# A change to a kernel

A Trainium2 kernel in Tile for eight cores. Each change is traced through the code before it is run; then its result is given, and at the end why.

## The inputs

From the reference program:

~~~python
kernel_name = 'mk_conv_seq_d2_conv_nhwc768_r2_0c302d'
~~~

The reference program's inputs, by name, type and shape, before any split over the cores:

~~~text
x: bfloat16 [4, 45, 90, 384]
L0_conv_w1: bfloat16 [2, 8, 48, 48]
L0_conv_b1: bfloat16 [2, 8, 48]
L0_conv_w2: bfloat16 [2, 8, 48, 48]
L0_conv_b2: bfloat16 [2, 8, 48]
L1_conv_w1: bfloat16 [2, 8, 48, 48]
L1_conv_b1: bfloat16 [2, 8, 48]
L1_conv_w2: bfloat16 [2, 8, 48, 48]
L1_conv_b2: bfloat16 [2, 8, 48]
~~~

## The kernel

This version passes the check below.

~~~python
import numpy as np
import ml_dtypes
import concourse.bass as bass
from concourse import mybir
from concourse.replica_groups import (
    CoreAddress,
    get_dma_mask_from_physical,
    logical_to_physical_core_id,
)
BF = mybir.dt.bfloat16
F32 = mybir.dt.float32
ALU = mybir.AluOpType
ACT = mybir.ActivationFunctionType
B, H, W, C = 4, 45, 90, 384
CB = 48
KW = 23
KWP = 24
NH = 12
HS = 6
LAM = 0.01
CORES = 8
def input_shard_spec():
    ax = ("core_a", "core_b", "hbm")
    spec = {}
    for layer in ("L0", "L1"):
        spec[f"{layer}_conv_w1"] = (None, ax, None, None)
        spec[f"{layer}_conv_w2"] = (None, ax, None, None)
        spec[f"{layer}_conv_b1"] = (None, ax, None)
        spec[f"{layer}_conv_b2"] = (None, ax, None)
    return spec
def row0(img):
    return -3 if img == B - 1 else 0
def _constants():
    cols = {}
    parts = []
    at = 0
    def add(name, m):
        nonlocal at
        m = np.asarray(m, np.float64)
        full = np.zeros((128, m.shape[1]))
        full[: m.shape[0]] = m
        cols[name] = (at, m.shape[0], m.shape[1])
        parts.append(full)
        at += m.shape[1]
    w = np.arange(W)[:, None]
    k = np.arange(KWP)[None, :]
    ang = 2 * np.pi * w * k / W
    live = (k < KW).astype(float)
    add("fw", np.concatenate([np.cos(ang) * live, -np.sin(ang) * live], 1) / np.sqrt(W))
    h = np.arange(H)
    kh = np.arange(H) - 22
    th = 2 * np.pi * np.outer(h, kh) / H
    c, s = np.cos(th) / np.sqrt(H), np.sin(th) / np.sqrt(H)
    bhr = np.zeros((2, H, 2, 2, H))
    bhi = np.zeros((2, H, 2, 2, H))
    for b in range(2):
        bhr[b, :, b, 0], bhr[b, :, b, 1] = c, -s
        bhi[b, :, b, 0], bhi[b, :, b, 1] = s, c
    add("bhr", bhr.reshape(2 * H, 4 * H))
    add("bhi", bhi.reshape(2 * H, 4 * H))
    early = at
    for name, r0 in (("fi0", 0), ("fi3", -3)):
        m = np.zeros((2, H, CORES, 2, HS))
        for r in range(CORES):
            for i in range(HS):
                hh = r0 + r * HS + i
                if 0 <= hh < H:
                    t = 2 * np.pi * kh * hh / H
                    cc, ss = np.cos(t) / np.sqrt(H), np.sin(t) / np.sqrt(H)
                    m[0, :, r, 0, i], m[1, :, r, 0, i] = cc, -ss
                    m[0, :, r, 1, i], m[1, :, r, 1, i] = ss, cc
        add(name, m.reshape(2 * H, CORES * 2 * HS))
    kk = np.arange(KW)
    amp = np.where(kk == 0, 1.0, 2.0) / np.sqrt(W)
    t = 2 * np.pi * np.outer(kk, np.arange(W)) / W
    fin = np.zeros((KW, 4, 4, 2, W))
    for j in range(4):
        fin[:, j, j, 0] = amp[:, None] * np.cos(t)
        fin[:, j, j, 1] = -amp[:, None] * np.sin(t)
    add("fin", fin.reshape(4 * KW, 8 * W))
    add("eye", np.eye(96))
    ind = np.zeros((4, 2 * H))
    ind[0, :H] = 1
    ind[1, H:] = 1
    add("ind", ind)
    table = np.concatenate(parts, 1).astype(np.float32).astype(ml_dtypes.bfloat16)
    return table, cols, early
def kernel(tc, ins, outs):
    nc = tc.nc
    x, out = ins["x"], outs[0]
    table, cols, early = _constants()
    ncol = table.shape[1]
    table_d = nc.inline_tensor(table, name="dft_tables")
    pid = nc.sync.partition_id()
    with (
        tc.sbuf_pool(name="const", bufs=1) as cp,
        tc.sbuf_pool(name="big", bufs=1) as bp,
        tc.sbuf_pool(name="work", bufs=2) as wp,
        tc.psum_pool(name="ps", bufs=4) as pp,
    ):
        cst = cp.tile([128, ncol], BF, name="cst")
        nc.scalar.dma_start(out=cst[:, 0:early], in_=table_d[:, 0:early])
        xw = []
        for p in range(2):
            t = bp.tile([W, 2, H, CB], BF, name=f"xw{p}")
            xw.append(t)
            for b in range(2):
                nc.sync.dma_start(
                    out=t[:, b],
                    in_=x[2 * p + b].rearrange("h w c -> w h c")[:, :, bass.ds(pid * CB, CB)],
                )
        nc.scalar.dma_start(out=cst[:, early:], in_=table_d[:, early:])
        def cc(name):
            a, rows, n = cols[name]
            return cst[0:rows, a : a + n]
        NW = 9
        W10, W10N, W20, W1R, W1I, W1IN, W2R, W2I, SP = range(NW)
        wst = cp.tile([96, NW, 96], BF, name="wst")
        nc.gpsimd.memset(wst[:], 0.0)
        for par in range(2):
            sl = slice(par * CB, (par + 1) * CB)
            e = nc.scalar if par == 0 else nc.gpsimd
            e.dma_start(out=wst[sl, W10, sl], in_=ins["L0_conv_w1"][0, 0])
            e.dma_start(out=wst[sl, W20, sl], in_=ins["L0_conv_w2"][0, 0])
            e.dma_start(out=wst[sl, W1R : W1I + 1, sl], in_=ins["L1_conv_w1"].rearrange("r n i o -> i (r n) o"))
            e.dma_start(out=wst[sl, W2R : W2I + 1, sl], in_=ins["L1_conv_w2"].rearrange("r n i o -> i (r n) o"))
        nc.gpsimd.tensor_scalar(wst[:, W10N], wst[:, W10], -1.0, None, ALU.mult)
        nc.gpsimd.tensor_scalar(wst[:, W20], wst[:, W20], 0.5, None, ALU.mult)
        nc.gpsimd.tensor_scalar(wst[:, W1IN], wst[:, W1I], -1.0, None, ALU.mult)
        brow = cp.tile([4, 2, CB], BF, name="brow")
        b2row = cp.tile([2, 8, CB], BF, name="b2row")
        for par in range(2):
            nc.sync.dma_start(out=brow[0:1, par], in_=ins["L0_conv_b1"][0, 0:1])
            nc.sync.dma_start(out=brow[1:2, par], in_=ins["L0_conv_b2"][0, 0:1])
            nc.sync.dma_start(out=brow[2:4, par], in_=ins["L1_conv_b1"][:, 0])
        nc.sync.dma_start(out=b2row[:, 0], in_=ins["L1_conv_b2"][:, 0])
        nc.gpsimd.tensor_copy(out=b2row[:, 1], in_=b2row[:, 0])
        nc.gpsimd.tensor_copy(out=b2row[:, 2:4], in_=b2row[:, 0:2])
        nc.gpsimd.tensor_copy(out=b2row[:, 4:8], in_=b2row[:, 0:4])
        pb = pp.tile([96, 1024], F32, name="pb", tag="ps")
        nc.tensor.matmul(pb[:, 0:4], lhsT=brow[:].rearrange("r a c -> r (a c)"), rhs=cc("eye")[0:4, 0:4], start=True, stop=True)
        bt = cp.tile([96, 6], F32, name="bt")
        nc.vector.tensor_copy(out=bt[:, 0:4], in_=pb[:, 0:4])
        bhi = cp.tile([96, 1], F32, name="bhi")
        blo = cp.tile([96, 1], F32, name="blo")
        nc.vector.tensor_scalar(bhi[:], bt[:, 1:2], 0.5, 0.5 * LAM, ALU.mult, ALU.add)
        nc.vector.tensor_scalar(blo[:], bt[:, 1:2], 0.5, -0.5 * LAM, ALU.mult, ALU.add)
        Vs = [bp.tile([92, CORES, 2, HS, NH], BF, name=f"V{i}") for i in range(B)]
        recv = [[bp.tile([W, HS, C], BF, name=f"rc{i}_{r}") for r in range(1, CORES)] for i in range(B)]
        xrs = []
        xf = x.rearrange("b h w c -> (b h) w c")
        for i in range(B):
            t = bp.tile([W, HS, C], BF, name=f"xr{i}")
            xrs.append(t)
            nc.sync.dma_start(
                out=t[:],
                in_=xf[bass.ds(pid * HS + (i * H + row0(i)), HS)].rearrange("h w c -> w h c"),
            )
        shared = [v[:] for v in Vs] + [t[:] for ts in recv for t in ts]
        with tc.collective(replica_groups=[list(range(CORES))], shared_outs=shared, sems=B + B * 7) as col:
            a2a = col.sems[:B]
            gat = [col.sems[B + 7 * i : B + 7 * i + 7] for i in range(B)]
            def front(p):
                z = bp.tile([2 * H, 2 * KWP, CB], BF, name="z", tag="z", bufs=1)
                xt = xw[p][:].rearrange("w b h c -> w (b h) c")
                for g in range(3):
                    ps = pp.tile([128, 2, 512], F32, name="psA", tag="ps")
                    for i in range(16):
                        nc.tensor.matmul(
                            ps[0:90, i // 8, (i % 8) * 48 : (i % 8) * 48 + 48],
                            lhsT=xt[:, :, 16 * g + i], rhs=cc("fw"), start=True, stop=True,
                        )
                    src = ps[0:90, :, 0:384].rearrange("p a (c k) -> p a c k", k=48)
                    dst = z[:, :, 16 * g : 16 * g + 16].rearrange("p k (a c) -> p a c k", a=2)
                    if g == 1:
                        nc.scalar.copy(out=dst, in_=src)
                    else:
                        nc.vector.tensor_copy(out=dst, in_=src)
                pq = wp.tile([96, 4, NH, H], BF, name="pq", tag="pq")
                for g in range(3):
                    ps = pp.tile([128, 2, 512], F32, name="psB", tag="ps")
                    for i in range(4):
                        kwh = 4 * g + i
                        o = ps[0:96, i // 2, (i % 2) * 180 : (i % 2) * 180 + 180]
                        for ri, nm in ((0, "bhr"), (1, "bhi")):
                            nc.tensor.matmul(
                                o, lhsT=z[:, ri * KWP + 2 * kwh : ri * KWP + 2 * kwh + 2, :].rearrange("p k c -> p (k c)"),
                                rhs=cc(nm), start=ri == 0, stop=ri == 1,
                            )
                    for a in range(2):
                        src = ps[0:96, a, 0:360].rearrange("p (k q h) -> p k q h", k=2, q=4)
                        dst = pq[:, :, 4 * g + 2 * a : 4 * g + 2 * a + 2, :].rearrange("p q k h -> p k q h")
                        if a == 0:
                            nc.scalar.copy(out=dst, in_=src)
                        else:
                            nc.vector.tensor_copy(out=dst, in_=src)
                return pq
            def mid(pq, b, img):
                P = pq[:, 2 * b].rearrange("p k h -> p (k h)")
                Q = pq[:, 2 * b + 1].rearrange("p k h -> p (k h)")
                def halves(ps, terms):
                    for n, (wi, src) in enumerate(terms):
                        for a in range(2):
                            nc.tensor.matmul(
                                ps[0:96, a, 0:270], lhsT=wst[:, wi], rhs=src[:, a * 270 : a * 270 + 270],
                                start=n == 0, stop=n == len(terms) - 1,
                            )
                hid = bp.tile([96, 540], BF, name="hid", tag="hid", bufs=1)
                ps = pp.tile([128, 2, 512], F32, name="ps1", tag="ps")
                halves(ps, [(W10, P), (W10N, Q)])
                nc.scalar.activation(out=hid[:].rearrange("p (a n) -> p a n", a=2), in_=ps[0:96, :, 0:270], func=ACT.Relu, bias=bt[:, 0:1])
                ps = pp.tile([128, 2, 512], F32, name="ps2", tag="ps")
                halves(ps, [(W20, hid[:])])
                t0 = wp.tile([96, 540], BF, name="t0", tag="t0")
                tm = bp.tile([96, 540], BF, name="tm", tag="tm", bufs=1)
                tmv = tm[:].rearrange("p (a n) -> p a n", a=2)
                nc.vector.tensor_scalar(tmv, ps[0:96, :, 0:270], bhi[:], 0.0, ALU.add, ALU.min)
                nc.vector.scalar_tensor_tensor(
                    t0[:].rearrange("p (a n) -> p a n", a=2), ps[0:96, :, 0:270], blo[:], tmv, ALU.add, ALU.max
                )
                sy = wp.tile([CB, H], BF, name="sy", tag="sy")
                nc.vector.tensor_tensor(sy[:], t0[0:CB, 0:H], t0[0:CB, 0:H][:, ::-1], ALU.add)
                nc.vector.tensor_copy(out=t0[0:CB, 0:H], in_=sy[:])
                o1 = wp.tile([96, NH, 3, H], BF, name="o1", tag="o1")
                for q, terms in (
                    (2, [(W1R, Q), (W1I, P), (W1I, t0[:])]),
                    (1, [(W1R, P), (W1IN, Q), (W1R, t0[:])]),
                ):
                    ps = pp.tile([128, 2, 512], F32, name="ps3", tag="ps")
                    halves(ps, terms)
                    nc.scalar.activation(
                        out=o1[:, :, q].rearrange("p (a k) h -> p a k h", a=2),
                        in_=ps[0:96, :, 0:270].rearrange("p a (k h) -> p a k h", h=H),
                        func=ACT.Relu, bias=bt[:, 1 + q : 2 + q],
                    )
                nc.gpsimd.tensor_scalar(o1[:, :, 0], o1[:, :, 2], -1.0, None, ALU.mult)
                s = bp.tile([2 * H, KWP, CB], BF, name="s", tag="s", bufs=1)
                for g in range(3):
                    ps = pp.tile([128, 2, 512], F32, name="ps4", tag="ps")
                    for i in range(4):
                        kwh = 4 * g + i
                        cs = slice(i * 96, i * 96 + 96)
                        la = o1[:, kwh, 1:3].rearrange("p q h -> p (q h)")
                        lb = o1[:, kwh, 0:2].rearrange("p q h -> p (q h)")
                        for a in range(2):
                            nc.tensor.matmul(ps[0:90, a, cs], lhsT=la, rhs=wst[:, W2R], start=i == 0, stop=False)
                        for a in range(2):
                            nc.tensor.matmul(ps[0:90, a, cs], lhsT=lb, rhs=wst[:, W2I], start=False, stop=False)
                        nc.tensor.matmul(ps[0:H, 1, cs], lhsT=t0[:, kwh * H : kwh * H + H], rhs=cc("eye"), start=False, stop=False)
                    for a in range(2):
                        nc.tensor.matmul(ps[0:90, a, 0:384], lhsT=cc("ind")[0:2], rhs=b2row[:].rearrange("r k c -> r (k c)"), start=False, stop=True)
                    cl = bp.tile([2 * H, 384], BF, name="cl", tag="cl", bufs=1)
                    nc.vector.tensor_scalar(cl[:], ps[0:90, 0, 0:384], -LAM, LAM, ALU.max, ALU.min)
                    nc.vector.tensor_tensor(
                        s[:, 8 * g : 8 * g + 8, :].rearrange("p k c -> p (k c)"), ps[0:90, 1, 0:384], cl[:], ALU.subtract
                    )
                U = wp.tile([92, CORES, 2, HS, NH], BF, name="U", tag="U")
                fi = cc("fi3" if img == B - 1 else "fi0")
                sv = s[:, 0:KW, :].rearrange("p k (j q) -> p (k j) q", j=4)
                uo = U[:].rearrange("p r i h q -> p (r i h) q")
                for g in range(2):
                    ps = pp.tile([128, 2, 512], F32, name="ps5", tag="ps")
                    nb = 2 if g == 0 else 1
                    for i in range(4 * nb):
                        nc.tensor.matmul(ps[0:92, i // 4, (i % 4) * 96 : (i % 4) * 96 + 96], lhsT=sv[:, :, 8 * g + i], rhs=fi, start=True, stop=True)
                    nc.scalar.copy(
                        out=uo[:, :, 8 * g : 8 * g + 4 * nb].rearrange("p n (a q) -> p a q n", a=nb),
                        in_=ps[0:92, 0:nb, 0:384].rearrange("p a (q n) -> p a q n", n=96),
                    )
                V = Vs[img]
                inc = col.remote_dma_broadcast_einops(
                    V[:].rearrange("p r i h q -> p r (i h q)"), U[:].rearrange("p r i h q -> p r (i h q)"),
                    remote_sem=a2a[img], rearrange="R p S f -> S p R f",
                )
                col.wait_inc(a2a[img], inc, acquire=[V[:]])
            def back(img):
                V, xr = Vs[img], xrs[img]
                fin = xr
                fm = cc("fin").rearrange("p (j i w) -> p j i w", j=4, i=2)
                for g in range(3):
                    ps = pp.tile([128, 2, 512], F32, name="ps6", tag="ps")
                    for j in range(4):
                        for i in range(2):
                            for a in range(2):
                                o = ps[0:90, a, 0:384].rearrange("p (r j q) -> p r j q", r=CORES, j=4)[:, :, j]
                                nc.tensor.matmul(o, lhsT=fm[:, j, i], rhs=V[:, :, i, 2 * g + a], start=j == 0 and i == 0, stop=False)
                    for a in range(2):
                        nc.tensor.matmul(ps[0:90, a, 0:384], lhsT=cc("eye")[0:90, 0:90], rhs=xr[:, 2 * g + a], start=False, stop=True)
                    if g == 1:
                        nc.vector.tensor_copy(out=fin[:, 2 * g : 2 * g + 2], in_=ps[0:90, :, 0:384])
                    else:
                        nc.scalar.copy(out=fin[:, 2 * g : 2 * g + 2], in_=ps[0:90, :, 0:384])
                for arm in tc.SwitchCoreId([mybir.EngineType.Pool], n=128):
                    r = arm.logical % CORES
                    base = arm.logical - r
                    root = logical_to_physical_core_id(base, 0)
                    if r:
                        addr = CoreAddress.from_physical(root)
                        col.remote_dma(
                            recv[img][r - 1][:], fin[:], remote_sem=gat[img][r - 1],
                            dma_engine_mask=get_dma_mask_from_physical(arm.pa.phys, root), pid=addr.pnc, routing_id=addr.rid,
                        )
                    else:
                        for q in range(1, CORES):
                            m = get_dma_mask_from_physical(logical_to_physical_core_id(base + q, 0), root)
                            col.wait_inc(gat[img][q - 1], m.bit_count(), acquire=[recv[img][q - 1][:]])
                for r in range(CORES):
                    src = fin if r == 0 else recv[img][r - 1]
                    h0 = row0(img) + r * HS
                    lo, hi = max(h0, 0), min(h0 + HS, H)
                    nc.sync.dma_start(
                        out=out[img, lo:hi].rearrange("h w c -> w h c"), in_=src[:, lo - h0 : hi - h0], cond=pid == 0
                    )
            pq0 = front(0)
            mid(pq0, 0, 0)
            mid(pq0, 1, 1)
            back(0)
            pq1 = front(1)
            back(1)
            mid(pq1, 0, 2)
            mid(pq1, 1, 3)
            back(2)
            back(3)
~~~

## The check

Each version is built for the chip and then run in the instruction-level simulator with its race detector on. The run must end, and the outputs must be finite and agree with the reference within bounds. A version can fail by a data race, a semaphore race, a deadlock, NaN or inf, wrong values, a read of memory that it has not written, or a refusal by the build. The simulator fills memory that was never written with NaN and refuses most reads of bytes that still belong to an earlier tile. Tile gives a tile its slot at its first write; tiles of one tag take their slots in the order in which the code first writes them, while other ready work may be reordered; a deadlock over slots is found when the kernel is built.

## Change 1, to the kernel above

~~~diff
--- before.py
+++ after.py
@@ -16,6 +16,7 @@
 KW = 23
 KWP = 24
 NH = 12
+KP = 32
 HS = 6
 LAM = 0.01
 CORES = 8
@@ -73,16 +74,16 @@
     kk = np.arange(KW)
     amp = np.where(kk == 0, 1.0, 2.0) / np.sqrt(W)
     t = 2 * np.pi * np.outer(kk, np.arange(W)) / W
-    fin = np.zeros((KW, 4, 4, 2, W))
-    for j in range(4):
-        fin[:, j, j, 0] = amp[:, None] * np.cos(t)
-        fin[:, j, j, 1] = -amp[:, None] * np.sin(t)
-    add("fin", fin.reshape(4 * KW, 8 * W))
+    fin = np.zeros((2, KP, 2, 2, W))
+    for j in range(2):
+        fin[0, :KW, j, j] = amp[:, None] * np.cos(t)
+        fin[1, :KW, j, j] = -amp[:, None] * np.sin(t)
+    add("fin", fin.reshape(128, 2 * W))
     add("eye", np.eye(96))
-    ind = np.zeros((4, 2 * H))
-    ind[0, :H] = 1
-    ind[1, H:] = 1
-    add("ind", ind)
+    one = np.zeros((2, NH, 3, H))
+    one[0, :, 1] = 1
+    one[1, :, 2] = 1
+    add("one", one.reshape(2, NH * 3 * H))
     table = np.concatenate(parts, 1).astype(np.float32).astype(ml_dtypes.bfloat16)
     return table, cols, early
 def kernel(tc, ins, outs):
@@ -98,25 +99,32 @@
         tc.sbuf_pool(name="work", bufs=2) as wp,
         tc.psum_pool(name="ps", bufs=4) as pp,
     ):
-        cst = cp.tile([128, ncol], BF, name="cst")
+        main = cols["one"][0]
+        cst = cp.tile([128, main], BF, name="cst")
         nc.scalar.dma_start(out=cst[:, 0:early], in_=table_d[:, 0:early])
         xw = []
         for p in range(2):
-            t = bp.tile([W, 2, H, CB], BF, name=f"xw{p}")
+            t = bp.tile([W, 128, CB], BF, name=f"xw{p}")
             xw.append(t)
+            nc.vector.memset(t[:, 2 * H :, :], 0.0)
             for b in range(2):
                 nc.sync.dma_start(
-                    out=t[:, b],
+                    out=t[:, b * H : b * H + H],
                     in_=x[2 * p + b].rearrange("h w c -> w h c")[:, :, bass.ds(pid * CB, CB)],
                 )
-        nc.scalar.dma_start(out=cst[:, early:], in_=table_d[:, early:])
+        nc.scalar.dma_start(out=cst[:, early:], in_=table_d[:, early:main])
         def cc(name):
             a, rows, n = cols[name]
             return cst[0:rows, a : a + n]
-        NW = 9
-        W10, W10N, W20, W1R, W1I, W1IN, W2R, W2I, SP = range(NW)
-        wst = cp.tile([96, NW, 96], BF, name="wst")
+        NW = 8
+        W10, W10N, W20, W1R, W1I, W1IN, W2R, W2I = range(NW)
+        wst = cp.tile([98, NW, 96], BF, name="wst")
         nc.gpsimd.memset(wst[:], 0.0)
+        o1s = [bp.tile([98, NH, 3, H], BF, name=f"o1_{i}") for i in range(2)]
+        for t in o1s:
+            nc.scalar.dma_start(
+                out=t[96:98].rearrange("r k q h -> r (k q h)"), in_=table_d[0:2, main : main + NH * 3 * H]
+            )
         for par in range(2):
             sl = slice(par * CB, (par + 1) * CB)
             e = nc.scalar if par == 0 else nc.gpsimd
@@ -124,29 +132,34 @@
             e.dma_start(out=wst[sl, W20, sl], in_=ins["L0_conv_w2"][0, 0])
             e.dma_start(out=wst[sl, W1R : W1I + 1, sl], in_=ins["L1_conv_w1"].rearrange("r n i o -> i (r n) o"))
             e.dma_start(out=wst[sl, W2R : W2I + 1, sl], in_=ins["L1_conv_w2"].rearrange("r n i o -> i (r n) o"))
-        nc.gpsimd.tensor_scalar(wst[:, W10N], wst[:, W10], -1.0, None, ALU.mult)
-        nc.gpsimd.tensor_scalar(wst[:, W20], wst[:, W20], 0.5, None, ALU.mult)
-        nc.gpsimd.tensor_scalar(wst[:, W1IN], wst[:, W1I], -1.0, None, ALU.mult)
         brow = cp.tile([4, 2, CB], BF, name="brow")
-        b2row = cp.tile([2, 8, CB], BF, name="b2row")
         for par in range(2):
+            sl = slice(par * CB, (par + 1) * CB)
+            nc.sync.dma_start(out=wst[96:98, W2R, sl], in_=ins["L1_conv_b2"][:, 0])
             nc.sync.dma_start(out=brow[0:1, par], in_=ins["L0_conv_b1"][0, 0:1])
             nc.sync.dma_start(out=brow[1:2, par], in_=ins["L0_conv_b2"][0, 0:1])
             nc.sync.dma_start(out=brow[2:4, par], in_=ins["L1_conv_b1"][:, 0])
-        nc.sync.dma_start(out=b2row[:, 0], in_=ins["L1_conv_b2"][:, 0])
-        nc.gpsimd.tensor_copy(out=b2row[:, 1], in_=b2row[:, 0])
-        nc.gpsimd.tensor_copy(out=b2row[:, 2:4], in_=b2row[:, 0:2])
-        nc.gpsimd.tensor_copy(out=b2row[:, 4:8], in_=b2row[:, 0:4])
-        pb = pp.tile([96, 1024], F32, name="pb", tag="ps")
-        nc.tensor.matmul(pb[:, 0:4], lhsT=brow[:].rearrange("r a c -> r (a c)"), rhs=cc("eye")[0:4, 0:4], start=True, stop=True)
-        bt = cp.tile([96, 6], F32, name="bt")
-        nc.vector.tensor_copy(out=bt[:, 0:4], in_=pb[:, 0:4])
+        nc.gpsimd.tensor_scalar(wst[0:96, W10N], wst[0:96, W10], -1.0, None, ALU.mult)
+        nc.gpsimd.tensor_scalar(wst[0:96, W20], wst[0:96, W20], 0.5, None, ALU.mult)
+        nc.gpsimd.tensor_scalar(wst[0:96, W1IN], wst[0:96, W1I], -1.0, None, ALU.mult)
+        pb = pp.tile([128, 2, 512], F32, name="pb", tag="ps")
+        nc.tensor.matmul(pb[0:96, 0, 0:4], lhsT=brow[:].rearrange("r a c -> r (a c)"), rhs=cc("eye")[0:4, 0:4], start=True, stop=True)
+        bt = cp.tile([96, 4], F32, name="bt")
         bhi = cp.tile([96, 1], F32, name="bhi")
         blo = cp.tile([96, 1], F32, name="blo")
-        nc.vector.tensor_scalar(bhi[:], bt[:, 1:2], 0.5, 0.5 * LAM, ALU.mult, ALU.add)
-        nc.vector.tensor_scalar(blo[:], bt[:, 1:2], 0.5, -0.5 * LAM, ALU.mult, ALU.add)
-        Vs = [bp.tile([92, CORES, 2, HS, NH], BF, name=f"V{i}") for i in range(B)]
-        recv = [[bp.tile([W, HS, C], BF, name=f"rc{i}_{r}") for r in range(1, CORES)] for i in range(B)]
+        def biases():
+            nc.vector.tensor_copy(out=bt[:], in_=pb[0:96, 0, 0:4])
+            nc.vector.tensor_scalar(bhi[:], bt[:, 1:2], 0.5, 0.5 * LAM, ALU.mult, ALU.add)
+            nc.vector.tensor_scalar(blo[:], bt[:, 1:2], 0.5, -0.5 * LAM, ALU.mult, ALU.add)
+        ss = [bp.tile([2 * H, 2, KP, 24], BF, name=f"s{i}") for i in range(2)]
+        t0s = [bp.tile([96, NH, 2 * H], BF, name=f"t0_{i}") for i in range(2)]
+        for t in t0s:
+            nc.gpsimd.memset(t[:], 0.0)
+        for t in ss:
+            nc.gpsimd.memset(t[:, :, KW:], 0.0)
+        Vs = [bp.tile([128, 2, CORES, HS * NH], BF, name=f"V{i}") for i in range(B)]
+        recv = [[bp.tile([W, HS, C], BF, name=f"rc{i}_{r}") for r in range(1, CORES)] for i in range(B - 1)]
+        recv.append(recv[0])
         xrs = []
         xf = x.rearrange("b h w c -> (b h) w c")
         for i in range(B):
@@ -156,140 +169,171 @@
                 out=t[:],
                 in_=xf[bass.ds(pid * HS + (i * H + row0(i)), HS)].rearrange("h w c -> w h c"),
             )
-        shared = [v[:] for v in Vs] + [t[:] for ts in recv for t in ts]
+        shared = [v[:] for v in Vs] + [t[:] for ts in recv[: B - 1] for t in ts]
         with tc.collective(replica_groups=[list(range(CORES))], shared_outs=shared, sems=B + B * 7) as col:
             a2a = col.sems[:B]
             gat = [col.sems[B + 7 * i : B + 7 * i + 7] for i in range(B)]
-            def front(p):
-                z = bp.tile([2 * H, 2 * KWP, CB], BF, name="z", tag="z", bufs=1)
-                xt = xw[p][:].rearrange("w b h c -> w (b h) c")
+            zs = {}
+            def bank(name):
+                return pp.tile([128, 2, 512], F32, name=name, tag="ps")
+            def wdft(p):
+                z = wp.tile([2 * H, 2 * KWP, CB], BF, name="z", tag="z", bufs=1)
+                zs[p] = z
+                xt = xw[p][:]
                 for g in range(3):
-                    ps = pp.tile([128, 2, 512], F32, name="psA", tag="ps")
+                    ps = bank("psA")
                     for i in range(16):
                         nc.tensor.matmul(
-                            ps[0:90, i // 8, (i % 8) * 48 : (i % 8) * 48 + 48],
+                            ps[:, i // 8, (i % 8) * 48 : (i % 8) * 48 + 48],
                             lhsT=xt[:, :, 16 * g + i], rhs=cc("fw"), start=True, stop=True,
                         )
                     src = ps[0:90, :, 0:384].rearrange("p a (c k) -> p a c k", k=48)
                     dst = z[:, :, 16 * g : 16 * g + 16].rearrange("p k (a c) -> p a c k", a=2)
                     if g == 1:
+                        nc.vector.tensor_copy(out=dst, in_=src)
+                    else:
+                        nc.scalar.copy(out=dst, in_=src)
+                    yield
+            def mid(img):
+                p, b = img // 2, img % 2
+                z = zs[p]
+                pq = wp.tile([96, 2, NH, H], BF, name="pq", tag="pq")
+                for g in range(2):
+                    ps = bank("psB")
+                    nb = 2 if g == 0 else 1
+                    for i in range(4 * nb):
+                        kwh = 8 * g + i
+                        o = ps[0:96, i // 4, 0:360].rearrange("p (q k h) -> p k q h", q=2, k=4)[:, i % 4]
+                        for ri, nm in ((0, "bhr"), (1, "bhi")):
+                            nc.tensor.matmul(
+                                o, lhsT=z[:, ri * KWP + 2 * kwh : ri * KWP + 2 * kwh + 2, :].rearrange("p k c -> p (k c)"),
+                                rhs=cc(nm)[:, b * 90 : b * 90 + 90].rearrange("p (q h) -> p q h", q=2), start=ri == 0, stop=ri == 1,
+                            )
+                    src = ps[0:96, 0:nb, 0:360].rearrange("p a (q n) -> p a q n", q=2)
+                    dst = pq[:, :, 8 * g : 8 * g + 4 * nb].rearrange("p q (a k) h -> p a q (k h)", a=nb)
+                    if g == 0:
                         nc.scalar.copy(out=dst, in_=src)
                     else:
                         nc.vector.tensor_copy(out=dst, in_=src)
-                pq = wp.tile([96, 4, NH, H], BF, name="pq", tag="pq")
-                for g in range(3):
-                    ps = pp.tile([128, 2, 512], F32, name="psB", tag="ps")
-                    for i in range(4):
-                        kwh = 4 * g + i
-                        o = ps[0:96, i // 2, (i % 2) * 180 : (i % 2) * 180 + 180]
-                        for ri, nm in ((0, "bhr"), (1, "bhi")):
-                            nc.tensor.matmul(
-                                o, lhsT=z[:, ri * KWP + 2 * kwh : ri * KWP + 2 * kwh + 2, :].rearrange("p k c -> p (k c)"),
-                                rhs=cc(nm), start=ri == 0, stop=ri == 1,
-                            )
-                    for a in range(2):
-                        src = ps[0:96, a, 0:360].rearrange("p (k q h) -> p k q h", k=2, q=4)
-                        dst = pq[:, :, 4 * g + 2 * a : 4 * g + 2 * a + 2, :].rearrange("p q k h -> p k q h")
-                        if a == 0:
-                            nc.scalar.copy(out=dst, in_=src)
-                        else:
-                            nc.vector.tensor_copy(out=dst, in_=src)
-                return pq
-            def mid(pq, b, img):
-                P = pq[:, 2 * b].rearrange("p k h -> p (k h)")
-                Q = pq[:, 2 * b + 1].rearrange("p k h -> p (k h)")
+                    yield
+                P = pq[:, 0].rearrange("p k h -> p (k h)")
+                Q = pq[:, 1].rearrange("p k h -> p (k h)")
                 def halves(ps, terms):
                     for n, (wi, src) in enumerate(terms):
                         for a in range(2):
                             nc.tensor.matmul(
-                                ps[0:96, a, 0:270], lhsT=wst[:, wi], rhs=src[:, a * 270 : a * 270 + 270],
+                                ps[0:96, a, 0:270], lhsT=wst[0:96, wi], rhs=src[:, a * 270 : a * 270 + 270],
                                 start=n == 0, stop=n == len(terms) - 1,
                             )
-                hid = bp.tile([96, 540], BF, name="hid", tag="hid", bufs=1)
-                ps = pp.tile([128, 2, 512], F32, name="ps1", tag="ps")
+                hid = wp.tile([96, 540], BF, name="hid", tag="hid")
+                ps = bank("ps1")
                 halves(ps, [(W10, P), (W10N, Q)])
                 nc.scalar.activation(out=hid[:].rearrange("p (a n) -> p a n", a=2), in_=ps[0:96, :, 0:270], func=ACT.Relu, bias=bt[:, 0:1])
-                ps = pp.tile([128, 2, 512], F32, name="ps2", tag="ps")
+                yield
+                ps = bank("ps2")
                 halves(ps, [(W20, hid[:])])
-                t0 = wp.tile([96, 540], BF, name="t0", tag="t0")
-                tm = bp.tile([96, 540], BF, name="tm", tag="tm", bufs=1)
+                t0 = t0s[b]
+                tm = wp.tile([96, 540], BF, name="tm", tag="tm")
                 tmv = tm[:].rearrange("p (a n) -> p a n", a=2)
                 nc.vector.tensor_scalar(tmv, ps[0:96, :, 0:270], bhi[:], 0.0, ALU.add, ALU.min)
-                nc.vector.scalar_tensor_tensor(
-                    t0[:].rearrange("p (a n) -> p a n", a=2), ps[0:96, :, 0:270], blo[:], tmv, ALU.add, ALU.max
-                )
+                for a in range(2):
+                    nc.vector.scalar_tensor_tensor(
+                        t0[:, 6 * a : 6 * a + 6, 0:H], ps[0:96, a, 0:270].rearrange("p (k h) -> p k h", h=H), blo[:],
+                        tm[:, 270 * a : 270 * a + 270].rearrange("p (k h) -> p k h", h=H), ALU.add, ALU.max,
+                    )
                 sy = wp.tile([CB, H], BF, name="sy", tag="sy")
-                nc.vector.tensor_tensor(sy[:], t0[0:CB, 0:H], t0[0:CB, 0:H][:, ::-1], ALU.add)
-                nc.vector.tensor_copy(out=t0[0:CB, 0:H], in_=sy[:])
-                o1 = wp.tile([96, NH, 3, H], BF, name="o1", tag="o1")
+                nc.vector.tensor_tensor(sy[:], t0[0:CB, 0, 0:H], t0[0:CB, 0, 0:H][:, ::-1], ALU.add)
+                nc.vector.tensor_copy(out=t0[0:CB, 0, 0:H], in_=sy[:])
+                X = wp.tile([96, NH, H], BF, name="X", tag="X")
+                nc.vector.tensor_tensor(X[:], pq[:, 0], t0[:, :, 0:H], ALU.add)
+                yield
+                Xf = X[:].rearrange("p k h -> p (k h)")
+                o1 = o1s[b]
                 for q, terms in (
-                    (2, [(W1R, Q), (W1I, P), (W1I, t0[:])]),
-                    (1, [(W1R, P), (W1IN, Q), (W1R, t0[:])]),
+                    (2, [(W1R, Q), (W1I, Xf)]),
+                    (1, [(W1IN, Q), (W1R, Xf)]),
                 ):
-                    ps = pp.tile([128, 2, 512], F32, name="ps3", tag="ps")
+                    ps = bank("ps3")
                     halves(ps, terms)
                     nc.scalar.activation(
-                        out=o1[:, :, q].rearrange("p (a k) h -> p a k h", a=2),
+                        out=o1[0:96, :, q].rearrange("p (a k) h -> p a k h", a=2),
                         in_=ps[0:96, :, 0:270].rearrange("p a (k h) -> p a k h", h=H),
                         func=ACT.Relu, bias=bt[:, 1 + q : 2 + q],
                     )
-                nc.gpsimd.tensor_scalar(o1[:, :, 0], o1[:, :, 2], -1.0, None, ALU.mult)
-                s = bp.tile([2 * H, KWP, CB], BF, name="s", tag="s", bufs=1)
+                    if q == 2:
+                        nc.vector.tensor_scalar(o1[0:96, :, 0], o1[0:96, :, 2], -1.0, None, ALU.mult)
+                    yield
+                s = ss[b]
                 for g in range(3):
-                    ps = pp.tile([128, 2, 512], F32, name="ps4", tag="ps")
+                    ps = bank("ps4")
                     for i in range(4):
                         kwh = 4 * g + i
                         cs = slice(i * 96, i * 96 + 96)
                         la = o1[:, kwh, 1:3].rearrange("p q h -> p (q h)")
                         lb = o1[:, kwh, 0:2].rearrange("p q h -> p (q h)")
-                        for a in range(2):
-                            nc.tensor.matmul(ps[0:90, a, cs], lhsT=la, rhs=wst[:, W2R], start=i == 0, stop=False)
-                        for a in range(2):
-                            nc.tensor.matmul(ps[0:90, a, cs], lhsT=lb, rhs=wst[:, W2I], start=False, stop=False)
-                        nc.tensor.matmul(ps[0:H, 1, cs], lhsT=t0[:, kwh * H : kwh * H + H], rhs=cc("eye"), start=False, stop=False)
-                    for a in range(2):
-                        nc.tensor.matmul(ps[0:90, a, 0:384], lhsT=cc("ind")[0:2], rhs=b2row[:].rearrange("r k c -> r (k c)"), start=False, stop=True)
-                    cl = bp.tile([2 * H, 384], BF, name="cl", tag="cl", bufs=1)
+                        nc.tensor.matmul(ps[0:90, 0, cs], lhsT=la, rhs=wst[:, W2R], start=True, stop=False)
+                        nc.tensor.matmul(ps[0:90, 0, cs], lhsT=lb, rhs=wst[:, W2I], start=False, stop=True)
+                        nc.tensor.matmul(ps[0:90, 1, cs], lhsT=t0[:, kwh], rhs=cc("eye"), start=True, stop=True)
+                    cl = wp.tile([2 * H, 384], BF, name="cl", tag="cl")
+                    ev = wp.tile([2 * H, 384], BF, name="ev", tag="ev")
+                    tt = wp.tile([2 * H, 384], BF, name="tt", tag="tt")
+                    nc.scalar.copy(out=tt[:], in_=ps[0:90, 1, 0:384])
                     nc.vector.tensor_scalar(cl[:], ps[0:90, 0, 0:384], -LAM, LAM, ALU.max, ALU.min)
+                    nc.vector.tensor_tensor(ev[:], ps[0:90, 0, 0:384], cl[:], ALU.subtract)
+                    nk = 8 if g < 2 else 7
                     nc.vector.tensor_tensor(
-                        s[:, 8 * g : 8 * g + 8, :].rearrange("p k c -> p (k c)"), ps[0:90, 1, 0:384], cl[:], ALU.subtract
-                    )
-                U = wp.tile([92, CORES, 2, HS, NH], BF, name="U", tag="U")
+                        s[:, :, 8 * g : 8 * g + nk, :].rearrange("p j k q -> p k j q"),
+                        ev[:].rearrange("p (k j q) -> p k j q", j=2, q=24)[:, 0:nk],
+                        tt[:].rearrange("p (k j q) -> p k j q", j=2, q=24)[:, 0:nk], ALU.add,
+                    )
+                    yield
+                U = wp.tile([128, 2, CORES, HS, NH], BF, name="U", tag="U")
                 fi = cc("fi3" if img == B - 1 else "fi0")
-                sv = s[:, 0:KW, :].rearrange("p k (j q) -> p (k j) q", j=4)
-                uo = U[:].rearrange("p r i h q -> p (r i h) q")
+                sv = s[:].rearrange("p j k (l q) -> p (j k l) q", l=2)
+                uo = U[:].rearrange("p i r h q -> p (i r h) q")
                 for g in range(2):
-                    ps = pp.tile([128, 2, 512], F32, name="ps5", tag="ps")
+                    ps = bank("ps5")
                     nb = 2 if g == 0 else 1
                     for i in range(4 * nb):
-                        nc.tensor.matmul(ps[0:92, i // 4, (i % 4) * 96 : (i % 4) * 96 + 96], lhsT=sv[:, :, 8 * g + i], rhs=fi, start=True, stop=True)
+                        nc.tensor.matmul(ps[:, i // 4, (i % 4) * 96 : (i % 4) * 96 + 96], lhsT=sv[:, :, 8 * g + i], rhs=fi, start=True, stop=True)
                     nc.scalar.copy(
                         out=uo[:, :, 8 * g : 8 * g + 4 * nb].rearrange("p n (a q) -> p a q n", a=nb),
-                        in_=ps[0:92, 0:nb, 0:384].rearrange("p a (q n) -> p a q n", n=96),
-                    )
+                        in_=ps[:, 0:nb, 0:384].rearrange("p a (q n) -> p a q n", n=96),
+                    )
+                    if g == 0:
+                        yield
                 V = Vs[img]
-                inc = col.remote_dma_broadcast_einops(
-                    V[:].rearrange("p r i h q -> p r (i h q)"), U[:].rearrange("p r i h q -> p r (i h q)"),
-                    remote_sem=a2a[img], rearrange="R p S f -> S p R f",
-                )
+                if img == B - 1:
+                    for t in recv[0]:
+                        nc.gpsimd.memset(t[0:1, 0, 0:1], 0.0)
+                inc = 0
+                for j in range(2):
+                    for i in range(2):
+                        inc += col.remote_dma_broadcast_einops(
+                            V[64 * i : 64 * i + 64, j], U[64 * j : 64 * j + 64, i].rearrange("p r h q -> p r (h q)"),
+                            remote_sem=a2a[img], rearrange="R p S f -> S p R f",
+                        )
                 col.wait_inc(a2a[img], inc, acquire=[V[:]])
+                yield
             def back(img):
                 V, xr = Vs[img], xrs[img]
                 fin = xr
-                fm = cc("fin").rearrange("p (j i w) -> p j i w", j=4, i=2)
+                fm = cc("fin").rearrange("p (j w) -> p j w", j=2)
+                Vv = V[:].rearrange("p j r (h q) -> p r j h q", q=NH)
                 for g in range(3):
-                    ps = pp.tile([128, 2, 512], F32, name="ps6", tag="ps")
-                    for j in range(4):
-                        for i in range(2):
-                            for a in range(2):
-                                o = ps[0:90, a, 0:384].rearrange("p (r j q) -> p r j q", r=CORES, j=4)[:, :, j]
-                                nc.tensor.matmul(o, lhsT=fm[:, j, i], rhs=V[:, :, i, 2 * g + a], start=j == 0 and i == 0, stop=False)
-                    for a in range(2):
-                        nc.tensor.matmul(ps[0:90, a, 0:384], lhsT=cc("eye")[0:90, 0:90], rhs=xr[:, 2 * g + a], start=False, stop=True)
-                    if g == 1:
-                        nc.vector.tensor_copy(out=fin[:, 2 * g : 2 * g + 2], in_=ps[0:90, :, 0:384])
+                    ps = bank("ps6")
+                    eye = g == 1
+                    for j in range(2):
+                        for a in range(2):
+                            o = ps[0:90, a, 0:384].rearrange("p (r d j q) -> p r d j q", r=CORES, d=2, j=2)[:, :, :, j]
+                            nc.tensor.matmul(o, lhsT=fm[:, j], rhs=Vv[:, :, :, 2 * g + a], start=j == 0 or not eye, stop=not eye)
+                    if eye:
+                        for a in range(2):
+                            nc.tensor.matmul(ps[0:90, a, 0:384], lhsT=cc("eye")[0:90, 0:90], rhs=xr[:, 2 * g + a], start=False, stop=True)
+                        nc.scalar.copy(out=fin[:, 2 * g : 2 * g + 2], in_=ps[0:90, :, 0:384])
                     else:
-                        nc.scalar.copy(out=fin[:, 2 * g : 2 * g + 2], in_=ps[0:90, :, 0:384])
+                        nc.vector.tensor_tensor(fin[:, 2 * g : 2 * g + 2], ps[0:90, :, 0:384], xr[:, 2 * g : 2 * g + 2], ALU.add)
+                    yield
                 for arm in tc.SwitchCoreId([mybir.EngineType.Pool], n=128):
                     r = arm.logical % CORES
                     base = arm.logical - r
@@ -311,13 +355,19 @@
                     nc.sync.dma_start(
                         out=out[img, lo:hi].rearrange("h w c -> w h c"), in_=src[:, lo - h0 : hi - h0], cond=pid == 0
                     )
-            pq0 = front(0)
-            mid(pq0, 0, 0)
-            mid(pq0, 1, 1)
-            back(0)
-            pq1 = front(1)
-            back(1)
-            mid(pq1, 0, 2)
-            mid(pq1, 1, 3)
-            back(2)
-            back(3)
+                yield
+            F0, F1 = wdft(0), wdft(1)
+            M = [mid(i) for i in range(B)]
+            K = [back(i) for i in range(B)]
+            def go(seq):
+                for g in seq:
+                    next(g, None)
+            go([F0] * 4)
+            biases()
+            m0, m1, m2, m3 = M
+            go([m0, m0, m0, m1, m0, m1, m0, F1, m0, m1, m0, F1, m0, m1, m0, F1, m0, m1, m0, m1])
+            go([m1, F1, m1, m2, m1, m2, m1, m3, K[0], m2, m3, K[0], m2, K[0], K[0], m3, m1])
+            go([m2, m3, m2, m3, K[1], m2, m3, K[1], m2, K[1], m3, K[1], m2, m3, m2, m3, m2, m3])
+            go([m2] * 12)
+            go([m3, K[2], m3, K[2], m3, K[2], m3, K[2]] + [m3] * 12)
+            go([K[1]] * 5 + [K[2]] * 5 + [K[3]] * 5)
~~~

### Trace

1. The diff, in order.
 - Constants: `KP = 32`. "fin" becomes `(2, KP, 2, 2, W)`, 128 rows by 180 columns. "ind" goes and "one" comes (2 rows, 1620 columns). "fi0" and "fi3" lie outside every hunk.
 - Loads: `cst` stops at `main`, `xw` is padded to 128 rows, and `wst` and the new `o1s` have 98 partitions. `b2row` goes, and b2 lands in `wst[96:98, W2R]`.
 - Set-up: `pb` takes the common PSUM shape and `biases()` runs later. `ss` and `t0s` are persistent, `t0s` zeroed whole and `ss` in k = 23..31. `Vs` becomes `[128, 2, CORES, 72]`, and `recv[3]` is `recv[0]`.
 - Bodies: `wdft`, `mid` and `back` are generators. psB is done per image, `X` holds P + t0, ps4 splits into two banks, and `U` becomes `[128, 2, CORES, HS, NH]`. There are four broadcasts per image, a memset on `recv[0]`, and a new ps6.
 - Tail: an explicit interleaving through `go`.

2. Loads and space. Does anything read unwritten bytes? `xw[:, 90:]` is zeroed and rows 0..89 come from two DMAs. `wst[:]` is zeroed over 98 partitions, then b2 is written at rows 96..97 of W2R, so W2I keeps zeros there. `o1s` rows 96..97 come from "one", `main + 1620` being the table's end. `recv` falls from 28 tiles to 21 of 4608 bytes, a saving of 32256 bytes, more than the growth of the other tiles. Closed.

3. psA and psB. `ps[:, i // 8, ...]` writes 128 rows, and 0..89 are read. In psB, `o` is `[96, 2, 45]` with step 180 between q values. Its rhs, columns `b*90 .. b*90+89` of "bhr", is image b's (q, h) block, since the table is laid out (b, q, h). Each ri pair starts and stops before the next kwh starts. The PSUM page of the Trainium skill says that a first matmul clears bits and not data, so finished columns survive. Consistent.

4. Hidden layer. Old terms W1I·P + W1I·t0 become W1I·(P + t0), the same apart from one bf16 rounding. `t0[:, k, 0:45]` is written by two `scalar_tensor_tensor` calls, each with one PSUM input, and columns 45..89 stay zero from the memset. Consistent.

5. ps4. Is the bias right? `la` takes q = 1, 2; its row 96 is one for q = 1 and its row 97 one for q = 2. Hence b2 real goes to output rows 0..44 and b2 imaginary to rows 45..89. `lb` meets zeros of W2I. Bank 1 gets t0 through the identity, zero in rows 45..89. Then v − clip(v) + t0 equals the old result. `s` is laid out j, k, 24, with k = 23..31 zero and nk = 7 on the last group (k 16..22). Closed.

6. ps5 and `U`. What is the column order of `fi`? The table is `m = np.zeros((2, H, CORES, 2, HS))`, filled by `m[0, :, r, 0, i]` and reshaped to 96 columns, so column n = 12r + 6·(re/im) + h. No hunk touches it, the first hunk's +1 shift being carried unchanged into the second. The matmul uses `rhs=fi` whole, so PSUM column n keeps that order.
 The old destination was `U[92, CORES, 2, HS, NH]` flattened as `(r i h)`, which is the same order. The new one is `U[:].rearrange("p i r h q -> p (i r h) q")`, so flat n = 48i + 6r + h.
 The copy pairs n with n: in `p a (q n) -> p a q n`, out `p n (a q) -> p a q n`.

7. By hand, n = 0..5: r 0, real, lands at i 0, r 0, which is right. n = 6..11: r 0, imaginary, lands at i 0, r 1, a real slot meant for core 1. n = 12..17: r 1, real, lands at i 0, r 2. n = 48..53: r 4, real, lands at i 1, r 0, an imaginary slot. n = 90..95: r 7, imaginary, lands at i 1, r 7, right.
 Does a later permutation undo it? The broadcast is `V[64*i : 64*i + 64, j]` from `U[64*j : 64*j + 64, i]` with `p r (h q)`, and S in `"R p S f -> S p R f"` is the r axis of `U`. It takes i and r by their labels. `back` reads V partitions 64i + 2k + l against "fin" rows `fin[0]` (cosine) and `fin[1]` (minus sine), so it trusts the label too. Nothing undoes it. Core 1 thus uses core 0's imaginary part as its real part, and core 0 uses core 4's real rows as its imaginary part. The data is finite and misplaced for every image.

8. ps6. For g = 0 and 2, both j start; their columns are disjoint (d, q for each j), so data stays. For g = 1, j = 1 overwrites on clear bits and the identity then adds over all columns. `fin` = `xr` is updated elementwise in place. Sound.

9. Slots. By the end of the second `go`, m0 has taken 11 steps and m1 6. F1 begins after m1's second step, the last reader of the first z. m3's first step comes after m1's step 6, the last reader of m1's `pq`. `o1s[1]` and `t0s[1]` are rewritten by m3 after m1's step 9. Four PSUM slots hold `pb` and three psA tiles. No cycle shows.

10. `recv[0]` reuse. Could image 3's gather overwrite tiles still being stored on core 0? K[0]'s fourth step, with the stores, is coded before m3's step 11. The memset of `t[0:1, 0, 0:1]` overlaps each store's read, every r including slice row 0, so it waits for those stores. The broadcasts follow it in code, and peers send only after `a2a[3]`. No data edge ties memset to broadcast, but the stores date from far earlier than U of image 3. A possible race, not a shown one.

11. Weighing. The misordered `U` in steps 6 and 7 happens on every schedule, in all four images, on all cores. The values are bounded, so no NaN is implied, and nothing found stops the build or the run. The residual x is still added correctly, so the only escape is a convolution term too small for the bounds, which is unlikely. The `recv[0]` ordering is a weaker second. The forecast is a completed run with wrong finite outputs.

Verdict before the run: it gives wrong values (chance of passing: 4 in 100).

### Result

The version failed with a data race.

~~~text
concourse.bass_interp.WorkerRaceCondition: Worker process crashed during simulation: 1 (exit code 1)
Worker 1 raised bass_rust.RaceCondition: Multi-core race on rc0_2_163: prior op issued by core 0, current op issued by core 2 (detected on core 0)
WRITE(rc0_2_163) without proper synchronization with prior op WRITE(rc0_2_163) which is core 0 Pool instruction #19, but this WRITE is only synchronized with core 0 Pool instructions through #17.
Prior Instruction I-1381 :  PL Memset wait:S[DMAHW2_88]>=64 out=[dt.bfloat16@rc0_2_163_set:[[2304, 1], [1, 1]]] mode=Const constant=0  update:S[Pool_88]++1 layer=timed_kernel
Current Instruction I-1678 :  PL RemoteDMAHostgenTriggerAnt wait:S[monotonic_255]>=R[Pool_monotonic_255_cnt] out=[dt.bfloat16@rc0_2_163_set:[[2304, 90], [1, 2304]]] in=[dt.bfloat16@xr3_189_set:[[2304, 90], [1, 2304]]] local_sem_update=SyncUpdate(sync_type='semaphore', id=133, ant_name='DMAHOSTGEN0_88', update_mode='sem-add-imm', update_value=16, update_reg=None) dma_engine_masks=[65535] alu_ops=[0] n_srcs=[1] n_dsts=[1] dst_core_ids=[4] dst_routing_ids=[0] dst_write_sems=[127] dst_write_sem_names=['collective_26_88'] src_core_ids=[256] src_read_sems=[256] src_read_sem_names=['']  layer=timed_k [cut]
Prior Instruction Traceback:
File "kernel.py", line 372, in kernel
go([m3, K[2], m3, K[2], m3, K[2], m3, K[2]] + [m3] * 12)
File "kernel.py", line 364, in go
next(g, None)
File "kernel.py", line 308, in mid
nc.gpsimd.memset(t[0:1, 0, 0:1], 0.0)
Current Instruction Traceback:
File "kernel.py", line 373, in kernel
go([K[1]] * 5 + [K[2]] * 5 + [K[3]] * 5)
File "kernel.py", line 364, in go
next(g, 
~~~

## Trying a fix

Step 10 found it: core 0's Pool #19 is the memset of `rc0_2`, and core 2's image 3 gather is synchronized only through #17. The broadcast must depend on all seven memsets; `U` can carry that edge. Steps 6 and 7 hold too, so the "fi" tables need order (i, r, h).

~~~diff
--- before.py
+++ after.py
@@ -62,5 +62,5 @@
     early = at
     for name, r0 in (("fi0", 0), ("fi3", -3)):
-        m = np.zeros((2, H, CORES, 2, HS))
+        m = np.zeros((2, H, 2, CORES, HS))
         for r in range(CORES):
             for i in range(HS):
@@ -69,6 +69,6 @@
                     t = 2 * np.pi * kh * hh / H
                     cc, ss = np.cos(t) / np.sqrt(H), np.sin(t) / np.sqrt(H)
-                    m[0, :, r, 0, i], m[1, :, r, 0, i] = cc, -ss
-                    m[0, :, r, 1, i], m[1, :, r, 1, i] = ss, cc
+                    m[0, :, 0, r, i], m[1, :, 0, r, i] = cc, -ss
+                    m[0, :, 1, r, i], m[1, :, 1, r, i] = ss, cc
         add(name, m.reshape(2 * H, CORES * 2 * HS))
     kk = np.arange(KW)
@@ -307,4 +307,5 @@
                     for t in recv[0]:
                         nc.gpsimd.memset(t[0:1, 0, 0:1], 0.0)
+                        nc.vector.tensor_tensor(U[0:1, 0, 0, 0, 0:1], U[0:1, 0, 0, 0, 0:1], t[0:1, 0, 0:1], ALU.add)
                 inc = 0
                 for j in range(2):
~~~

Each added zero leaves `U` unchanged but reads a cleared `recv[0]` tile and writes a source of the first broadcast, so stores, memsets and additions precede it. Every peer needs that broadcast's count before its image 3 gather. The tables now match `U`, with the same 96 columns and no new space. The main risks are another race hidden behind the first and a numerical slip elsewhere; neither shows in the code, so passing is likely. Chance of passing: 85 in 100.

The patched version passed the check.

The run confirms the two mends together: the build, the detector and the output comparison all accept them; nothing was run on a chip. It cures the race, since the first broadcast of image 3 now waits for the additions. The additions run on all eight cores although only core 0 receives a gather, so the others wait without need. The "fi" mend was not run alone, so the effect of the old column order is unmeasured.

## Why change 1 failed

The deciding rule, as the message applies it, is that an earlier write's completion must reach the remote writer through waits, or through an explicit drain followed by waits; place in the Pool queue is not completion. Before the change each image had its own receive tiles, so nothing needed this order. For "fi", a flattened view must list its axes as the table's columns do.

On a chip only the checker objects, because the one-element memset is long over before the gather can arrive.

The trace in hindsight. Step 10 reached the place and let it go: "the stores date from far earlier than U of image 3". That weighs elapsed time, and it weighs the stores against the gather. The memset is itself a write to bytes that the peers overwrite. What mattered was whether any wait hands its completion to another core, and a broadcast reading only `U`, none of whose writers here waits for the memset, shows that none does.

Step 11 then ranked this as the weaker fault, although the missing edge is certain and stopped the simulation.

The column-order finding of steps 6 and 7 recounts correctly: 12r + 6i + h against 48i + 6r + h. The patched version removes it with `m = np.zeros((2, H, 2, CORES, HS))`.

To carry over. When a receive buffer is reused across cores and a dummy write is meant to carry the order, check that the signal sent to the peers waits for that write's completion, for example through a shared operand, or through a wait on the completion of that write or of a later compute instruction on the engine that made it. Coding it earlier on the queue, or its happening much earlier, is not enough for the detector.
